# A change to a kernel

A Trainium2 kernel in raw Bass for eight cores. Each change is traced through the code before it is run; then its result is given, and at the end why.

## The inputs

From the reference program:

~~~python
kernel_name = 'mk_cond_seq_d2_seqx_r4_e12c2b'
~~~

The reference program's inputs, by name, type and shape, before any split over the cores:

~~~text
x: float32 [8, 512, 288]
cond_1152: float32 [8, 288]
L0_cond_W_qkv: float32 [288, 864]
L0_cond_b_qkv: float32 [864]
L0_cond_W_proj: float32 [288, 288]
L0_cond_b_proj: float32 [288]
L0_cond_W_fc1: float32 [288, 1152]
L0_cond_b_fc1: float32 [1152]
L0_cond_W_fc2: float32 [1152, 288]
L0_cond_b_fc2: float32 [288]
L0_cond_W_ada: float32 [288, 1728]
L0_cond_b_ada: float32 [1728]
L1_cond_ln1_w: float32 [288]
L1_cond_ln1_b: float32 [288]
L1_cond_wq: float32 [288, 288]
L1_cond_wk: float32 [288, 288]
L1_cond_wv: float32 [288, 288]
L1_cond_wo: float32 [288, 288]
L1_cond_wo_b: float32 [288]
L1_cond_ln2_w: float32 [288]
L1_cond_ln2_b: float32 [288]
L1_cond_fc1_w: float32 [288, 1152]
L1_cond_fc1_b: float32 [1152]
L1_cond_fc2_w: float32 [1152, 288]
L1_cond_fc2_b: float32 [288]
L1_cond_ada_w: float32 [288, 1728]
L1_cond_ada_b: float32 [1728]
~~~

## The kernel

This version passes the check below. Parts that the changes do not touch are left out, as marked.

~~~python
import numpy as np
import concourse.bass as bass
from concourse import mybir
from contextlib import ExitStack
F32 = mybir.dt.float32
F32R = mybir.dt.float32r
ALU = mybir.AluOpType
ACT = mybir.ActivationFunctionType
AX = mybir.AxisListType
CORES, LAYERS = 8, 2
TOK, C, HEADS = 512, 288, 16
HD = C // HEADS
FF = 4 * C
P = 128
TT = TOK // P
HALF = TOK // 2
HT = HALF // P
TAIL = C - 2 * P
CREP = 2 * P + 3 * TAIL
KT_TAIL = 3 * TAIL + 2
FT = FF // P
PAIRS = (FT + 1) // 2
HP = HEADS // 2
SIDE = 64
SLOTS = 3
Q_PARTS = (0, 0, 1)
K_PARTS = (0, 1, 0)
KS = SLOTS * HD
KM = KS + 2
QK_UNITS = (((0, 0, 6), (0, 6, 6)), ((0, 12, 4), (1, 12, 4)), ((1, 0, 6), (1, 6, 6)))
QK_RING = 2
STACKS = ((2, ((0, 0), (0, 1))), (2, ((0, 2), (1, 0))), (2, ((1, 1), (1, 2))), (1, ((0, 0), (0, 1))),
          (1, ((1, 0), (1, 1))), (0, ((0, 0), (0, 1))), (0, ((0, 2), (1, 0))), (0, ((1, 1), (1, 2))))
GROUP = 4
GROUPS = HEADS // GROUP
VW = HD + 1
VPAD = (HEADS - 1) * VW + 32
PER_PAIR = 4
PER_GROUP = 2 * GROUP
NS = 2 * GROUPS * PER_GROUP
AHEAD = 13
BLOCKS = NS // GROUP
MX_RING = 4
W_RING = 3
SCALE = float(HD) ** -0.5
EPS = (1e-6, 1e-5)
(W_QKV0, W_QKV1, W_QKV_TAIL, W_PROJ, W_PROJ_TAIL, W_FC1_0, W_FC1_1, W_FC1_TAIL,
 W_FC2_0, W_FC2_1, W_FC2_2) = range(11)
CHUNKS = 11
TAILS = (W_QKV_TAIL, W_PROJ_TAIL, W_FC1_TAIL)
GATED = {W_PROJ: 0, W_PROJ_TAIL: 0, W_FC2_0: 1, W_FC2_1: 1, W_FC2_2: 1}
FC2_TILES = {W_FC2_0: (0, 4), W_FC2_1: (4, 8), W_FC2_2: (8, 9)}
ADA_ROWS = ((0, 1), (3,), (4,))
ADA_GATE = (None, 2, 5)
def pair_heads(unit, tile, lp):
    which, first, _ = QK_UNITS[unit][tile]
    return which, first // 2 + lp
def stack_of(which, p):
    return next(e for e, (u, ab) in enumerate(STACKS) if any(pair_heads(u, *x) == (which, p) for x in ab))
def schedule():
# ... lines 61 to 69 left out
    for layer in range(LAYERS):
        at = attention_steps(layer)
        extra = {t: [] for t in range(-AHEAD, NS)}
        for off, step in first_half_rest(layer):
# ... lines 74 to 86 left out
        for off, step in early_half(layer):
# ... lines 88 to 96 left out
def layer_start(layer, chunk):
    return layer == 0 and chunk in (W_QKV0, W_QKV1)
def split_counts(layer, chunk):
    tails = sum(n in TAILS for n in range(chunk + 1))
    return (CHUNKS - len(TAILS)) * layer + chunk + 1 - tails, len(TAILS) * layer + tails
def pre_steps(layer, h):
    return [("ln", 0, layer, h), ("tr", 0, layer, h), ("mod", 0, layer, h), ("split", 0, layer, h)]
def sel_steps(layer, h, unit):
    return [("sel", layer, h, e) for e, (u, _) in enumerate(STACKS) if u == unit]
def qk_steps(layer, h):
    if h == 1:
        return [("qk", layer, h, 2), ("qk_out", layer, h, 2)] + sel_steps(layer, h, 2)
    return ([("qk", layer, h, 2), ("qk", layer, h, 1), ("qk_out", layer, h, 2)] + sel_steps(layer, h, 2)
            + [("qk_out", layer, h, 1), ("qk", layer, h, 0)] + sel_steps(layer, h, 1) + [("qk_out", layer, h, 0)]
            + sel_steps(layer, h, 0))
def first_half_rest(layer):
    at = [(-AHEAD, ("v", layer, HT)), (-AHEAD + 1, ("v_out", layer, HT)), (-AHEAD + 1, ("v", layer, HT + 1)),
          (-AHEAD + 2, ("v_out", layer, HT + 1))]
    t = -AHEAD + 3
    for u in (1, 0):
        at += [(t, ("qk", layer, 1, u)), (t + 1, ("qk_out", layer, 1, u))]
        t += 3
        for step in sel_steps(layer, 1, u):
            at.append((t, step))
            t += 2
    return at
def v_steps(layer, h):
    tiles = [HT * h + i for i in range(HT)]
    return [("v", layer, tt) for tt in tiles] + [("v_out", layer, tt) for tt in tiles]
def early_half(layer):
    at = [(0, ("tro", layer, 0)), (1, ("tro_hi", layer, 0)), (1, ("tro_lo", layer, 0)),
          (3, ("proj", layer, 0)), (4, ("proj", layer, 1)), (5, ("x1", layer, 0)), (6, ("x1", layer, 1)),
          (7, ("ln", 1, layer, 0)), (11, ("tr", 1, layer, 0)), (13, ("mod", 1, layer, 0)), (14, ("split", 1, layer, 0))]
    for u in range(PAIRS):
        at += [(16 + 2 * u, ("fc1", layer, 0, u)), (17 + 2 * u, ("fc1_out", layer, 0, u))]
    return at
def late_steps(layer):
    late = (HT, HT + 1)
# ... lines 135 to 162 left out
def attention_steps(layer):
    at = {t: [] for t in range(-AHEAD, NS + 8)}
    for t in range(-AHEAD, NS):
        if t >= 0:
            at[t].append(("s2", layer, t))
        s = t + AHEAD
        if s < NS:
            at[t].append(("s1", layer, s))
            if s % PER_PAIR == PER_PAIR - 1:
                m = s // PER_PAIR
                at[t + 1].append(("mx_hi", layer, m))
                at[t + 2].append(("mx_lo", layer, m))
                at[t + 3].append(("mx", layer, m))
                at[t + 4].append(("mx_out", layer, m))
    for n in range(BLOCKS):
        at[GROUP * n + 5 if n < BLOCKS - 1 else NS].append(("pv", layer, n))
        if n % 2:
            end = GROUP * n + 6 if n < BLOCKS - 1 else NS
            at[end].append(("o_out", layer, n // 2))
            at[end + 1].append(("ot", layer, n // 2))
            at[end + 2].append(("o_norm", layer, n // 2))
    return at
FIRST_LOADS = (W_PROJ, W_PROJ_TAIL, W_FC1_0)
LATER_WEIGHTS = (
    ((W_FC1_0, None, -10), (W_FC1_1, -11, -2), (W_FC1_TAIL, -11, 0), (W_FC2_0, -8, 8), (W_FC2_1, 2, 16), (W_FC2_2, 3, 24)),
    ((W_FC1_0, None, -12), (W_FC1_1, None, -8), (W_FC2_0, -10, 2), (W_FC2_1, -6, 10), (W_FC2_2, -6, 16)))
EARLY_AT = 38
ADA_AT = ((-8, ("ada_row", 1, 0)), (-7, ("ada_load", 1, 1)), (-6, ("ada_t", 1, 0)), (4, ("ada_gate", 1, 2)),
          (5, ("ada_row", 1, 1)), (6, ("ada_load", 1, 2)), (7, ("ada_t", 1, 1)), (16, ("ada_row", 1, 2)),
          (17, ("ada_gate", 1, 5)), (18, ("ada_t", 1, 2)), (19, ("b2_gate", 1)))
STEPS = schedule()
NBANK = 8
S1_BANKS, S2_BANKS, PV_BANK, LIN_BANKS = (0, 1, 2), (3, 4), 5, (6, 7)
WIDE_BANKS = (6, 7, 0, 1, 2, 3, 4)
BANK = {}
# ... lines 198 to 200 left out
    def add(ring, *unit):
        n = turn.get(ring, 0)
        turn[ring] = n + 1
        b = ring[n % len(ring)]
        BANK[unit] = (b, had[b])
        had[b] += 1
# ... lines 207 to 224 left out
        elif s[0] in ("qk", "sel", "v", "proj", "fc1", "fc2", "ot", "mx", "ada_row", "ada_t", "ada_gate"):
            add(lin, *s)
bank_units()
def two_layers(nc, x_in, cond, mask_in, ident_in, W, out):
    ctx = ExitStack()
    with ctx:
        def sb(name, shape, dt=F32):
            return ctx.enter_context(nc.sbuf_tensor(name, list(shape), dt))
        def sem(name):
            return ctx.enter_context(nc.semaphore(name))
        def sems(name, count):
            return [sem(f"{name}{n}") for n in range(count)]
        w_qkv = sb("w_qkv", (P, 5, 3 * C), F32R)
        w_proj = sb("w_proj", (P, 5, C), F32R)
        w_fc1 = sb("w_fc1", (P, 5, FF), F32R)
        w_fc2 = sb("w_fc2", (P, 2, FT, C), F32R)
        w_stage = sb("w_stage", (P, W_RING, FF))
        q_stack = sb("q_stack", (P, HP, TOK), F32R)
        k_stack = sb("k_stack", (P, HP, TOK), F32R)
        qk_hi = sb("qk_hi", (P, QK_RING, 2, HALF), F32R)
        qk_lo = sb("qk_lo", (P, QK_RING, 2, HALF), F32R)
        sel = sb("sel", (P, 2, 2, 3, P), F32R)
        v_sb = sb("v_sb", (P, TT, VPAD))
        probs = sb("probs", (P, 2, GROUP, TOK))
        o_sb = sb("o_sb", (P, HALF))
        on = sb("on", (P, HT, CREP))
        osum = sb("osum", (P, HT, GROUP, 1))
        hid = sb("hid", (P, 2, FT, HALF), F32R)
        uf = sb("uf", (P, FT * HALF))
        hact = [sb("hpre", (P, 5, HALF), F32R), sb("hpost", (P, 5, HALF), F32R)]
# ... lines 255 to 270 left out
        def ada_buf(layer, pair):
            return ada_bufs[2 if layer else pair]
        csil = sb("csil", (P, 4, 3))
        csil_bc = sb("csil_bc", (P, 3, P))
        ada_rows = hf[0:2 * 32, :, :].rearrange("p k n -> p (k n)")[:, 0:CREP]
        mod_a = sb("mod_a", (P, LAYERS, 2, 3))
        mod_b = sb("mod_b", (P, LAYERS, 2, 3))
        mod_t = sb("mod_t", (P, 3))
        ln_wb = sb("ln_wb", (P, 4, 3))
        gate = sb("gate", (P, LAYERS, 2, C))
        gate_b2 = sb("gate_b2", (P, LAYERS, C))
        ps_bank = [ctx.enter_context(nc.psum_tensor(f"ps{n}", [P, TOK], F32)) for n in range(NBANK)]
        bank_done, bank_free = sems("bank_done", NBANK), sems("bank_free", NBANK)
        const_in, lomask_in, cond_in, x_in_sem, ln_in = sem("const_in"), sem("lomask_in"), sem("cond_in"), sems("x_in", 2), sem("ln_in")
        zeroed, v_ones, sel_step, sel_set, qk_ones = sem("zeroed"), sem("v_ones"), sem("sel_step"), sem("sel_set"), sem("qk_ones")
        cond_exp, cond_step, ada_in, b2_in = sem("cond_exp"), sem("cond_step"), sems("ada_in", 3), sem("b2_in")
        ada_step, gate_ready = sem("ada_step"), sem("gate_ready")
        w_in, w_gated, w_high, w_low = sems("w_in", W_RING), sem("w_gated"), sem("w_high"), sem("w_low")
        w_tail_step, w_tail = sem("w_tail_step"), sem("w_tail")
        ln_step, rstd_done, xn_ready = sems("ln_step", 2), sems("rstd_done", 2), sems("xn_ready", 2)
        mod_done, hi_done, lo_done = sems("mod_done", 2), sems("hi_done", 2), sems("lo_done", 2)
        qkh_done = sem("qkh_done")
        mx_hi, mx_lo, mx_in = sem("mx_hi"), sem("mx_lo"), sems("mx_in", MX_RING)
        pv_half = sem("pv_half")
        osum_done, on_ready, tro_hi = sem("osum_done"), sem("on_ready"), sem("tro_hi")
        gb_done, gelu_done = sem("gb_done"), sem("gelu_done")
        hid_hi, hid_lo_dve, hid_lo_pool = sem("hid_hi"), sem("hid_lo_dve"), sem("hid_lo_pool")
        stored = sem("stored")
        def wait(eng, s, value):
            if value > 0:
                eng.wait_ge(s, value)
        def bank_to_fill(eng, *unit):
            b, n = BANK[unit]
            wait(eng, bank_free[b], n)
            return ps_bank[b], bank_done[b]
        def bank_filled(eng, *unit):
            b, n = BANK[unit]
            eng.wait_ge(bank_done[b], n + 1)
            return ps_bank[b], bank_free[b]
        def taken_out(eng, *unit):
            b, n = BANK[unit]
            eng.wait_ge(bank_free[b], n + 1)
        def qk_use(layer, h, u):
            units = [s for s in STEPS if s[0] == "qk"]
            return units.index(("qk", layer, h, u))
        def qk_unit_before(n):
            return [s for s in STEPS if s[0] == "qk"][n][1:]
        def last_stack(layer, h, u):
            return ("sel", layer, h, max(e for e, (v, _) in enumerate(STACKS) if v == u))
        def ln_before(n, layer, h):
            norms = [s[1:] for s in STEPS if s[0] == "ln"]
            at = norms.index((n, layer, h))
            return norms[at - 1] if at else None
        def pair_no(layer, m):
            return NS // PER_PAIR * layer + m
        def pv_read(eng, layer, n):
            if n % 2 == 0:
                eng.wait_ge(pv_half, BLOCKS // 2 * layer + n // 2 + 1)
            else:
                bank_filled(eng, "pv", layer, n // 2)
        def weights_ready(eng, layer, chunk):
            main, tail = split_counts(layer, chunk)
            eng.wait_ge(w_low, main)
            eng.wait_ge(w_tail, tail)
        def chunk_dmas(layer, chunk):
            w = W[layer]
            if chunk in (W_QKV0, W_QKV1, W_QKV_TAIL):
                parts, bias = w["qkv"], w["b_qkv"]
            elif chunk in (W_PROJ, W_PROJ_TAIL):
                parts, bias = [w["proj"]], w["b_proj"]
            elif chunk in (W_FC1_0, W_FC1_1, W_FC1_TAIL):
                parts, bias = [w["fc1"]], w["b_fc1"]
            else:
# ... lines 344 to 360 left out
        def chunk_in(layer, chunk):
            n = CHUNKS * layer + chunk
            loads = sum(len(chunk_dmas(*divmod(m, CHUNKS))) for m in range(n + 1) if m % W_RING == n % W_RING)
            return w_in[n % W_RING], 16 * loads
        def stage(layer, chunk):
            return w_stage[:, (CHUNKS * layer + chunk) % W_RING, :]
        def qkv_over(eng):
            for tt in range(TT):
                taken_out(eng, "v", 0, tt)
            for h in range(2):
                for u in range(len(QK_UNITS)):
                    taken_out(eng, "qk", 0, h, u)
        block = ctx.enter_context(nc.Block())
        @block.sync
        def _(sp):
            sp.wait_ge(zeroed, 1)
            sp.dma_start(csil[:, 0, 0:2], cond[0, 0:2 * P].rearrange("(k p) -> p k", p=P), allow_slow_non_contiguous=True).then_inc(cond_in, 16)
            sp.dma_start(csil[0:TAIL, 0, 2:3], cond[0, 2 * P:C].rearrange("(p o) -> p o", o=1)).then_inc(cond_in, 16)
            def load_ada(layer, pair):
                cols = slice(2 * C * pair, 2 * C * (pair + 1))
                w, b, buf, landed = W[layer]["ada"], W[layer]["b_ada"], ada_buf(layer, pair), ada_in[2 if layer else pair]
                if layer == 1:
                    before = (0, 2) if pair == 0 else (1, pair - 1)
                    taken_out(sp, "ada_row", *before)
                    if ADA_GATE[before[1]] is not None:
                        taken_out(sp, "ada_gate", before[0], ADA_GATE[before[1]])
                sp.dma_start(buf[:, 0:2, :], w[0:2 * P, cols].rearrange("(k p) n -> p k n", p=P)).then_inc(landed, 16)
                sp.dma_start(buf[0:TAIL, 2, :], w[2 * P:C, cols]).then_inc(landed, 16)
                sp.dma_start(buf[TAIL:TAIL + 1, 2, :], b[cols].rearrange("(o n) -> o n", o=1)).then_inc(landed, 16)
            def load_b2(layer):
                sp.dma_start(gate_b2[:, layer, :], W[layer]["b_fc2"].rearrange("(o n) -> o n", o=1).to_broadcast([P, C])).then_inc(b2_in, 16)
            def load_chunk(layer, chunk):
                n = CHUNKS * layer + chunk
                if n >= W_RING:
                    main, tail = split_counts(*divmod(n - W_RING, CHUNKS))
                    wait(sp, w_low, main)
                    wait(sp, w_tail, tail)
                for cols, rows, src in chunk_dmas(layer, chunk):
                    dst = w_stage[rows, n % W_RING, cols]
                    if src.shape[0] > P:
                        dst, src = dst.rearrange("p (k n) -> p k n", n=C), src.rearrange("(k p) n -> p k n", p=P)
                    sp.dma_start(dst, src).then_inc(w_in[n % W_RING], 16)
            def load_x(h):
                sp.dma_start(x[:, HT * h:HT * (h + 1), :],
                             x_in[0, HALF * h:HALF * (h + 1), :].rearrange("(t p) n -> p t n", p=P)).then_inc(x_in_sem[h], 16)
            for step in STEPS:
                kind, args = step[0], step[1:]
                if kind == "ada_c":
                    load_x(0)
                    sp.dma_start(ident[:, :], ident_in).then_inc(const_in, 16)
                elif kind == "consts":
                    sp.dma_start(lomask[:, :], mask_in).then_inc(lomask_in, 16)
                    load_x(1)
                elif kind == "ada_load":
                    load_ada(*args)
                elif kind == "b2_load":
                    load_b2(0)
                    load_b2(1)
                    sp.wait_ge(zeroed, 2)
                    for n, v in enumerate(W[1]["ln"]):
                        sp.dma_start(ln_wb[:, n, 0:2], v[0:2 * P].rearrange("(k p) -> p k", p=P), allow_slow_non_contiguous=True).then_inc(ln_in, 16)
                        for r in range(3):
                            sp.dma_start(ln_wb[TAIL * r:TAIL * (r + 1), n, 2:3], v[2 * P:C].rearrange("(p o) -> p o", o=1)).then_inc(ln_in, 16)
                elif kind == "w_load":
                    load_chunk(*args)
                elif kind == "mx_out":
                    layer, m = args
                    r, h, p = pair_no(layer, m) % MX_RING, m // HP, m % HP
                    taken_out(sp, "mx", layer, m)
                    for i in range(2):
                        sp.dma_start(q_stack[SIDE * i + KS:SIDE * i + KM, p, HALF * h:HALF * (h + 1)].bitcast(F32),
                                     mx_rows[2 * i:2 * i + 2, r, :].bitcast(F32)).then_inc(mx_in[r], 16)
                elif kind == "x2" and args[0] == LAYERS - 1:
                    tt = args[1]
                    taken_out(sp, "fc2", LAYERS - 1, tt)
                    sp.dma_start(out[0, P * tt:P * (tt + 1), :], x[:, tt, :]).then_inc(stored, 16)
            sp.wait_ge(stored, 16 * TT)
        @block.tensor
        def _(pe):
            mm, tr = nc.tensor.matmul, nc.tensor.transpose
            pairs = [(0, 0), (1, 1), (2, 0), (3, 1), (0, 2), (1, 3)]
            def split_products(ps, left, right):
                for i, (a, w) in enumerate(pairs):
                    mm(ps, left(a if left.acts else w), right(w if left.acts else a), start=(i == 0), stop=False)
                return mm(ps, left(4), right(4), start=False, stop=True)
            class Acts:
                def __init__(self, kind, tok):
                    self.tile, self.tok, self.acts = hact[kind], tok, True
                def __call__(self, k):
                    return self.tile[0:P if k < 4 else KT_TAIL, k, self.tok]
            class Weights:
                def __init__(self, tile, cols):
                    self.tile, self.cols, self.acts = tile, cols, False
                def __call__(self, k):
                    return self.tile[0:P if k < 4 else KT_TAIL, k, self.cols]
            def transposes(src, main, tail):
                ps, done = bank_to_fill(pe, *main)
                for f in range(2):
                    for i in range(HT):
                        last = tr(ps[:, HALF * f + P * i:HALF * f + P * (i + 1)], src[:, i, P * f:P * (f + 1)], ident[:, :])
                last.then_inc(done, 1)
                ps, done = bank_to_fill(pe, *tail)
                for i in range(HT):
                    last = tr(ps[0:3 * TAIL, P * i:P * (i + 1)], src[:, i, 2 * P:CREP], ident[:, :])
                last.then_inc(done, 1)
            pe.wait_ge(const_in, 16)
            for step in STEPS:
                kind, args = step[0], step[1:]
                if kind == "ada_row":
# ... lines 470 to 475 left out
                    for k in range(3):
                        rows = P if k < 2 else TAIL + 1
                        for j, ch in enumerate(ADA_ROWS[pair]):
                            b0 = C * (ch % 2)
                            last = mm(ps[32 * j:32 * (j + 1), 0:C], csil_bc[0:rows, k, 0:32], buf[0:rows, k, b0:b0 + C],
                                      start=(k == 0), stop=(k == 2))
                    last.then_inc(done, 1)
                elif kind == "ada_gate":
                    layer, ch = args
# ... lines 485 to 488 left out
                    for k in range(3):
                        rows = P if k < 2 else TAIL + 1
                        last = mm(ps[:, 0:C], csil_bc[0:rows, k, :], buf[0:rows, k, b0:b0 + C], start=(k == 0), stop=(k == 2))
                    last.then_inc(done, 1)
                elif kind == "ada_t":
                    layer, pair = args
# ... lines 495 to 497 left out
                    for f in range(2):
                        tr(ps[:, 64 * f:64 * f + n], ada_rows[0:n, P * f:P * (f + 1)], ident[0:n, 0:n])
                    tr(ps[0:3 * TAIL, 128:128 + n], ada_rows[0:n, 2 * P:CREP], ident[0:n, 0:n]).then_inc(done, 1)
                elif kind == "tr":
                    n, layer, h = args
                    pe.wait_ge(xn_ready[n], 2 * layer + h + 1)
                    transposes(xn, ("tr_main",) + args, ("tr_tail",) + args)
                elif kind == "qk":
# ... lines 506 to 509 left out
                    for b, (which, first, heads) in enumerate(QK_UNITS[u]):
                        c0, rows = C * which + HD * first, HD * heads
                        last = split_products(ps[0:rows, HALF * b:HALF * (b + 1)], Weights(w_qkv, slice(c0, c0 + rows)),
                                              Acts(0, slice(0, HALF)))
                    last.then_inc(done, 1)
                elif kind == "sel":
                    layer, h, e = args
                    u, both = STACKS[e]
                    r = qk_use(layer, h, u) % QK_RING
                    pe.wait_ge(sel_set, 1)
                    taken_out(pe, "qk", layer, h, u)
                    ps, done = bank_to_fill(pe, *step)
                    for b, (tile, lp) in enumerate(both):
# ... lines 523 to 525 left out
                        last = mm(half, sel[:, which, 1, lp, :], qk_lo[:, r, tile, :], start=False, stop=True)
                    last.then_inc(done, 1)
                elif kind == "v":
                    layer, tt = args
                    ps, done = bank_to_fill(pe, *step)
                    pe.wait_ge(lo_done[0], 2 * (2 * layer + tt // HT + 1))
                    weights_ready(pe, layer, W_QKV_TAIL)
                    split_products(ps[:, 0:C], Acts(0, slice(P * (tt % HT), P * (tt % HT + 1))),
                                   Weights(w_qkv, slice(2 * C, 3 * C))).then_inc(done, 1)
                elif kind == "s1":
                    layer, s = args
                    h, p, qt, i = s // 32, s // 4 % HP, s // 2 % 2, s % 2
                    if s % PER_PAIR == 0:
                        taken_out(pe, "sel", layer, 0, stack_of(1, p))
                        taken_out(pe, "sel", layer, 1, stack_of(1, p))
                        taken_out(pe, "sel", layer, h, stack_of(0, p))
                    ps, done = bank_to_fill(pe, *step)
                    rows, q0 = slice(SIDE * i, SIDE * i + KS), HALF * h + P * qt
                    mm(ps[:, :], q_stack[rows, p, q0:q0 + P], k_stack[rows, p, :], start=True, stop=True).then_inc(done, 1)
                elif kind == "mx":
                    layer, m = args
                    r = pair_no(layer, m) % MX_RING
                    pe.wait_ge(mx_lo, pair_no(layer, m) + 1)
                    ps, done = bank_to_fill(pe, *step)
                    for qt in range(2):
                        last = tr(ps[0:4, P * qt:P * (qt + 1)], mx_part[:, r, qt, :, :].rearrange("p i a -> p (i a)").bitcast(F32), ident[:, :])
                    last.then_inc(done, 1)
                elif kind == "s2":
                    layer, t = args
                    h, g, kk, j = t // 32, t // 8 % 4, t // 4 % 2, t % 4
                    p, i = 2 * g + j // 2, j % 2
                    if kk == 0 and i == 0:
                        no = pair_no(layer, HP * h + p)
                        pe.wait_ge(mx_in[no % MX_RING], 32 * (no // MX_RING + 1))
                    ps, done = bank_to_fill(pe, *step)
                    rows = slice(SIDE * i, SIDE * i + KM)
                    for a in range(2):
                        kt = 2 * kk + a
                        last = mm(ps[:, HALF * a:HALF * (a + 1)], k_stack[rows, p, P * kt:P * (kt + 1)],
                                  q_stack[rows, p, HALF * h:HALF * (h + 1)], start=True, stop=True)
                    last.then_inc(done, 1)
                elif kind == "pv":
                    layer, n = args
                    g, kk = n // 2, n % 2
                    if n == 0:
                        for tt in range(TT):
                            taken_out(pe, "v", layer, tt)
                        pe.wait_ge(v_ones, 2)
                    for t in (GROUP * n + GROUP - 2, GROUP * n + GROUP - 1):
                        taken_out(pe, "s2", layer, t)
                    if kk == 0:
                        bank_to_fill(pe, "pv", layer, g)
# ... lines 578 to 585 left out
                elif kind == "ot":
# ... lines 587 to 589 left out
                    for i in range(HT):
                        last = tr(ps[:, P * i:P * (i + 1)], o_sb[:, P * i:P * (i + 1)], ident[:, :])
                    last.then_inc(done, 1)
                elif kind == "tro":
                    layer, h = args
                    pe.wait_ge(on_ready, 2 * layer + h + 1)
                    transposes(on, ("tro_main",) + args, ("tro_tail",) + args)
                elif kind == "proj":
# ... lines 598 to 602 left out
                    split_products(ps[:, 0:C], Acts(1, slice(P * (tt % HT), P * (tt % HT + 1))),
                                   Weights(w_proj, slice(0, C))).then_inc(done, 1)
                elif kind == "fc1":
                    layer, h, u = args
# ... lines 607 to 609 left out
                    for f in range(2 * u, min(2 * u + 2, FT)):
                        last = split_products(ps[:, HALF * (f % 2):HALF * (f % 2 + 1)], Weights(w_fc1, slice(P * f, P * (f + 1))),
                                              Acts(1, slice(0, HALF)))
                    last.then_inc(done, 1)
                elif kind == "fc2":
                    layer, tt = args
# ... lines 616 to 618 left out
                    for c in range(3):
# ... lines 620 to 623 left out
                        for f in range(3 * c, 3 * c + 3):
                            for a, w in ((0, 0), (1, 0), (0, 1)):
                                last = mm(ps[:, 0:C], hid[:, a, f, P * i:P * (i + 1)], w_fc2[:, w, f, :],
                                          start=(f == 0 and a == 0 and w == 0), stop=(f == FT - 1 and w == 1))
                    last.then_inc(done, 1)
        @block.scalar
        def _(act):
            fn = nc.scalar.activation
            gelu = (ACT.Gelu_apprx_tanh, ACT.Gelu)
            for step in STEPS:
                kind, args = step[0], step[1:]
                if kind == "ada_c":
                    act.wait_ge(cond_in, 32)
                    fn(csil[:, 1, :], csil[:, 0, :], ACT.Exp, scale=-1.0).then_inc(cond_exp, 1)
                elif kind == "ada_row":
                    layer, pair = args
# ... lines 640 to 646 left out
                    fn(ada_rows[0:n, 2 * P:CREP].rearrange("p (r n) -> p r n", n=TAIL),
                       ps[0:n, None, 2 * P:C].to_broadcast([n, 3, TAIL]), ACT.Copy).then_inc(free, 1)
                elif kind == "ada_gate":
                    layer, ch = args
                    ps, free = bank_filled(act, *step)
                    fn(gate[:, layer, ch // 3, :], ps[:, 0:C], ACT.Copy).then_inc(free, 1)
                elif kind == "w_split" and layer_start(*args):
                    layer, chunk = args
                    act.wait_ge(*chunk_in(layer, chunk))
                    fn(w_qkv[:, chunk, :], stage(layer, chunk)[:, 0:3 * C], ACT.Copy).then_inc(w_high, 1)
                elif kind == "mod":
                    n, layer, h = args
# ... lines 659 to 677 left out
                elif kind == "qk_out":
                    layer, h, u = args
                    n = qk_use(layer, h, u)
                    rows = HD * QK_UNITS[u][0][2]
                    act.wait_ge(qk_ones, 1)
                    if n >= QK_RING:
                        bank_filled(act, *last_stack(*qk_unit_before(n - QK_RING)))
                    ps, _ = bank_filled(act, "qk", layer, h, u)
                    fn(qk_hi[0:rows, n % QK_RING, :, :].rearrange("p b n -> p (b n)"), ps[0:rows, :], ACT.Copy).then_inc(qkh_done, 1)
                elif kind == "sel" and args[2] % 2 == 0:
                    layer, h, e = args
                    u, both = STACKS[e]
                    which, p = pair_heads(u, *both[0])
                    if layer:
                        taken_out(act, "s2", layer - 1, NS - 1)
                        bank_filled(act, "s2", layer - 1, NS - 1)
                    ps, free = bank_filled(act, *step)
                    fn((q_stack, k_stack)[which][:, p:p + 2, HALF * h:HALF * (h + 1)],
                       ps[:, :].rearrange("p (b n) -> p b n", b=2), ACT.Copy).then_inc(free, 1)
                elif kind == "v_out":
                    layer, tt = args
                    if tt == 0:
                        act.wait_ge(v_ones, 2)
                    if layer:
                        pv_read(act, layer - 1, BLOCKS - 1)
                    ps, free = bank_filled(act, "v", layer, tt)
                    fn(v_sb[:, tt, 0:HEADS * VW].rearrange("p (h d) -> p h d", d=VW)[:, :, 0:HD],
                       ps[:, 0:C].rearrange("p (h d) -> p h d", d=HD), ACT.Copy).then_inc(free, 1)
                elif kind == "mx_hi":
                    layer, m = args
                    no = pair_no(layer, m)
                    taken_out(act, "s1", layer, PER_PAIR * m + PER_PAIR - 1)
                    fn(mx_part[:, no % MX_RING, :, :, 0], mx[:, no % MX_RING, :, :], ACT.Copy).then_inc(mx_hi, 1)
                elif kind == "mx_out":
                    layer, m = args
# ... lines 713 to 716 left out
                    ps, free = bank_filled(act, "mx", layer, m)
                    fn(mx_rows[:, no % MX_RING, :], ps[0:4, 0:HALF], ACT.Copy).then_inc(free, 1)
                elif kind == "s2":
                    layer, t = args
                    n = t // GROUP
                    ps, free = bank_filled(act, *step)
                    if t % GROUP == 0:
# ... lines 724 to 727 left out
                        else:
                            taken_out(act, "ada_row", 0, n)
                            if n:
                                taken_out(act, "ada_gate", 0, 2)
                    fn(probs[:, n % 2, t % GROUP, :], ps[:, :], ACT.Exp, scale=SCALE).then_inc(free, 1)
                elif kind == "o_out":
                    layer, g = args
                    G = 2 * GROUPS * layer + g
                    ps, free = bank_filled(act, "pv", layer, g)
                    if G:
                        bank_filled(act, "ot", *divmod(G - 1, 2 * GROUPS))
                    fn(o_sb[:, :], ps[:, 0:HALF], ACT.Copy).then_inc(free, 1)
                elif kind == "tro_hi":
                    layer, h = args
                    ps, _ = bank_filled(act, "tro_main", layer, h)
                    fn(hact[1][:, 0:2, :].rearrange("p f n -> p (f n)"), ps[:, :], ACT.Copy).then_inc(tro_hi, 1)
                    ps, _ = bank_filled(act, "tro_tail", layer, h)
                    fn(hact[1][0:3 * TAIL, 4, :], ps[0:3 * TAIL, 0:HALF], ACT.Copy).then_inc(tro_hi, 1)
                elif kind == "fc1_out":
                    layer, h, u = args
                    H = 2 * layer + h
# ... lines 749 to 756 left out
                    size = HALF * (min(2 * u + 2, FT) - 2 * u)
                    fn(uf[:, TOK * u:TOK * u + size], ps[:, 0:size], gelu[layer] if h else ACT.Copy).then_inc(free, 1)
                elif kind == "gelu" and args[1] == 0:
                    layer, h = args
# ... lines 761 to 766 left out
        def _(dve):
# ... lines 768 to 777 left out
            def norm(n, layer, h):
                H = 2 * layer + h
# ... lines 780 to 807 left out
            for step in STEPS:
# ... lines 809 to 842 left out
                elif kind == "w_split" and args[1] in TAILS:
# ... lines 844 to 856 left out
                    if chunk in GATED:
                        dve.wait_ge(gate_ready, layer + 1)
                        v.tensor_tensor(raw, raw, gate[0:rows, layer, 0, :], ALU.mult).then_inc(w_tail_step, 1)
                        dve.wait_ge(w_tail_step, 4 * layer + 2)
                    if rows < KT_TAIL:
                        v.memset(dst[3 * TAIL:KT_TAIL, 4, 0:cols].bitcast(F32), 0.0)
                    v.tensor_copy(dst[0:rows, 4, 0:cols], raw).then_inc(w_tail_step, 1)
                    dve.wait_ge(w_tail_step, 4 * layer + (1, 3, 4)[TAILS.index(chunk)])
                    stacked = dst[0:rows, 4, 0:cols]
# ... lines 866 to 869 left out
                elif kind == "split":
                    n, layer, h = args
                    H = 2 * layer + h
# ... lines 873 to 889 left out
                    layer, h, u = args
                    n = qk_use(layer, h, u)
                    rows = HD * QK_UNITS[u][0][2]
                    ps, free = bank_filled(dve, "qk", layer, h, u)
                    dve.wait_ge(qkh_done, n + 1)
                    v.tensor_tensor(qk_lo[0:rows, n % QK_RING, :, :].rearrange("p b n -> p (b n)"), ps[0:rows, :],
                                    qk_hi[0:rows, n % QK_RING, :, :].rearrange("p b n -> p (b n)").bitcast(F32),
                                    ALU.subtract).then_inc(free, 1)
                elif kind == "sel" and args[2] % 2:
                    layer, h, e = args
                    u, both = STACKS[e]
                    which, p = pair_heads(u, *both[0])
                    if layer:
                        bank_filled(dve, "s2", layer - 1, NS - 1)
                    ps, free = bank_filled(dve, *step)
                    v.tensor_copy((q_stack, k_stack)[which][:, p:p + 2, HALF * h:HALF * (h + 1)],
                                  ps[:, :].rearrange("p (b n) -> p b n", b=2)).then_inc(free, 1)
                elif kind == "s1":
                    layer, s = args
                    m, qt, i = s // PER_PAIR, s // 2 % 2, s % 2
                    no = pair_no(layer, m)
                    ps, free = bank_filled(dve, *step)
                    if s % PER_PAIR == 0:
                        wait(dve, mx_lo, no - MX_RING + 1)
                    v.tensor_reduce(mx[:, no % MX_RING, qt, i:i + 1], ps[:, :], AX.X, ALU.max, negate=True).then_inc(free, 1)
                elif kind == "mx_lo":
                    layer, m = args
                    no = pair_no(layer, m)
                    r = no % MX_RING
# ... lines 919 to 940 left out
                elif kind == "tro_lo":
                    layer, h = args
                    H = 2 * layer + h
# ... lines 944 to 957 left out
                elif kind == "hsplit":
                    layer, h, c = args
                    H = 2 * layer + h
# ... lines 961 to 973 left out
        def _(pool):
            g = nc.gpsimd
            g.memset(qk_hi[:, :, :, :].bitcast(F32), 1.0)
            g.memset(qk_lo[:, :, :, :].bitcast(F32), 0.0).then_inc(qk_ones, 1)
            g.memset(sel[:, :, :, :, :].bitcast(F32), 0.0).then_inc(sel_step, 1)
            pool.wait_ge(sel_step, 1)
            pool.wait_ge(const_in, 16)
            ident_pairs = ident[:, 0:6 * HD].rearrange("p (l i d) -> p l i d", l=3, i=2)
            for which, parts in enumerate((Q_PARTS, K_PARTS)):
                for slot, part in enumerate(parts):
                    last = g.tensor_copy(sel[:, which, part, :, :].rearrange("p l (i c) -> p l i c", c=SIDE)[:, :, :, HD * slot:HD * (slot + 1)],
                                         ident_pairs)
            g.tensor_copy(sel[:, 1, 0, :, :].rearrange("p l (i c) -> p l i c", c=SIDE)[:, :, :, KS:KM],
                          ident[:, None, None, P - 1:P].to_broadcast([P, 3, 2, 2])).then_inc(sel_set, 1)
            for step in STEPS:
                kind, args = step[0], step[1:]
                if kind == "b2_gate":
                    layer = args[0]
                    taken_out(pool, "ada_gate", layer, 2)
                    taken_out(pool, "ada_gate", layer, 5)
                    pool.wait_ge(b2_in, 32)
                    g.tensor_tensor(gate_b2[:, layer, :], gate_b2[:, layer, :], gate[:, layer, 1, :], ALU.mult).then_inc(gate_ready, 1)
                elif kind == "w_split" and args[1] not in TAILS:
                    layer, chunk = args
                    main = split_counts(layer, chunk)[0]
                    pool.wait_ge(*chunk_in(layer, chunk))
                    raw = stage(layer, chunk)
                    if layer and chunk == W_QKV0:
# ... lines 1002 to 1020 left out
                    if chunk in GATED:
                        pool.wait_ge(gate_ready, layer + 1)
                        gates = gate[:, layer, GATED[chunk]:GATED[chunk] + 1, :].to_broadcast(list(raw.shape))
                        g.tensor_tensor(raw, raw, gates, ALU.mult).then_inc(w_gated, 1)
                        pool.wait_ge(w_gated, 4 * layer + (W_PROJ, W_FC2_0, W_FC2_1, W_FC2_2).index(chunk) + 1)
                    if not layer_start(layer, chunk):
                        g.tensor_copy(high, raw).then_inc(w_high, 1)
                    pool.wait_ge(w_high, main)
                    g.tensor_tensor(low, raw, high.bitcast(F32), ALU.subtract).then_inc(w_low, 1)
                elif kind == "ln":
                    n, layer, h = args
                    pool.wait_ge(ln_step[n], 3 * (2 * layer + h + 1))
                    g.tensor_tensor(rstd[:, n, :], veps[:, n, :], neghalf[:, :], ALU.pow).then_inc(rstd_done[n], 1)
                elif kind == "split" and args[0] == 1:
                    n, layer, h = args
                    pool.wait_ge(xn_ready[1], 2 * layer + h + 1)
                    pool.wait_ge(gate_ready, layer + 1)
                    half = x[:, HT * h:HT * (h + 1), :]
                    g.tensor_tensor(half, half, gate_b2[:, layer:layer + 1, :].to_broadcast([P, HT, C]), ALU.add).then_inc(gb_done, 1)
                elif kind == "hsplit" and args[2] == 1:
                    layer, h, c = args
                    pool.wait_ge(hid_hi, 3 * (2 * layer + h) + c + 1)
                    part = uf[:, 3 * HALF * c:3 * HALF * (c + 1)].rearrange("p (f n) -> p f n", n=HALF)
                    high, low = (hid[:, a, 3 * c:3 * c + 3, :] for a in range(2))
                    g.tensor_tensor(low, part, high.bitcast(F32), ALU.subtract).then_inc(hid_lo_pool, 1)
_INS = ['x', 'cond_1152', 'L0_cond_W_qkv', 'L0_cond_b_qkv', 'L0_cond_W_proj', 'L0_cond_b_proj', 'L0_cond_W_fc1',
# ... lines 1047 to 1050 left out
def kernel(**inputs):
# ... lines 1052 to 1057 left out
    def give(name, a, split=False):
        for core, arrays in enumerate(cores):
            arrays[name] = _np.ascontiguousarray(a[core:core + 1] if split else a)
        shape, kind = cores[0][name].shape, _mybir.dt.from_np(cores[0][name].dtype)
        ap[name] = nc.dram_tensor(name, shape, kind, kind="ExternalInput").ap()
# ... lines 1063 to 1069 left out
    out = nc.dram_tensor("out_dram", (1, TOK, C), _mybir.dt.float32, kind="ExternalOutput").ap()
# ... lines 1071 to 1084 left out
~~~

## The check

Each version is built for the chip and then run in the instruction-level simulator with its race detector on. The run must end, and the outputs must be finite and agree with the reference within bounds. A version can fail by a data race, a semaphore race, a deadlock, NaN or inf, wrong values, a read of memory that it has not written, or a refusal by the build. The simulator fills memory that was never written with NaN and refuses most reads of bytes that still belong to an earlier tile. The race detector takes semaphore waits and drains, with what follows from them, as order. Queue order serves between TensorE's matmuls and transposes, except in the row-tile case below; on another engine it does not order a compute instruction's write after an earlier compute instruction's read, whatever the distance. It also counts as data races, when nothing orders them, two engines on one PSUM bank and 32-partition quadrant, reads included; two matmuls from different row tiles of one tiling mode into one bank and quadrant; and two Pool instructions in which different Q7 cores both read or both write the same 16 partitions, the cores being counted from each operand's start partition. A wait on an engine's compute instruction covers its earlier compute instructions. Most reads of SBUF or PSUM bytes last written under another tensor's name are refused, padding included.

## Change 1, to the kernel above

~~~diff
--- before.py
+++ after.py
@@ -116,10 +116,10 @@
     for u in (1, 0):
         at += [(t, ("qk", layer, 1, u)), (t + 1, ("qk_out", layer, 1, u))]
         t += 3
-        for step in sel_steps(layer, 1, u):
-            at.append((t, step))
+        if u:
+            at.append((t, ("sel", layer, 1, 4)))
             t += 2
-    return at
+    return at + [(PER_GROUP * g + PER_GROUP + 1, ("sel", layer, 1, e)) for g, e in enumerate((5, 6, 7, 3))]
 def v_steps(layer, h):
     tiles = [HT * h + i for i in range(HT)]
     return [("v", layer, tt) for tt in tiles] + [("v_out", layer, tt) for tt in tiles]
@@ -239,7 +239,7 @@
         w_fc1 = sb("w_fc1", (P, 5, FF), F32R)
         w_fc2 = sb("w_fc2", (P, 2, FT, C), F32R)
         w_stage = sb("w_stage", (P, W_RING, FF))
-        q_stack = sb("q_stack", (P, HP, TOK), F32R)
+        q_stack = sb("q_stack", (P, 2, HP, HALF), F32R)
         k_stack = sb("k_stack", (P, HP, TOK), F32R)
         qk_hi = sb("qk_hi", (P, QK_RING, 2, HALF), F32R)
         qk_lo = sb("qk_lo", (P, QK_RING, 2, HALF), F32R)
@@ -282,7 +282,7 @@
         ps_bank = [ctx.enter_context(nc.psum_tensor(f"ps{n}", [P, TOK], F32)) for n in range(NBANK)]
         bank_done, bank_free = sems("bank_done", NBANK), sems("bank_free", NBANK)
         const_in, lomask_in, cond_in, x_in_sem, ln_in = sem("const_in"), sem("lomask_in"), sem("cond_in"), sems("x_in", 2), sem("ln_in")
-        zeroed, v_ones, sel_step, sel_set, qk_ones = sem("zeroed"), sem("v_ones"), sem("sel_step"), sem("sel_set"), sem("qk_ones")
+        zeroed, v_ones, sel_step, sel_set, qk_ones, q_zeroed = sem("zeroed"), sem("v_ones"), sem("sel_step"), sem("sel_set"), sem("qk_ones"), sem("q_zeroed")
         cond_exp, cond_step, ada_in, b2_in = sem("cond_exp"), sem("cond_step"), sems("ada_in", 3), sem("b2_in")
         ada_step, gate_ready = sem("ada_step"), sem("gate_ready")
         w_in, w_gated, w_high, w_low = sems("w_in", W_RING), sem("w_gated"), sem("w_high"), sem("w_low")
@@ -328,6 +328,11 @@
                 eng.wait_ge(pv_half, BLOCKS // 2 * layer + n // 2 + 1)
             else:
                 bank_filled(eng, "pv", layer, n // 2)
+        def q_over(eng, layer, h, which, p):
+            if h and not which:
+                bank_filled(eng, "s2", layer, PER_GROUP * (p // 2) + PER_GROUP - 1)
+            elif layer and (which or not h):
+                bank_filled(eng, "s2", layer - 1, NS - 1)
         def weights_ready(eng, layer, chunk):
             main, tail = split_counts(layer, chunk)
             eng.wait_ge(w_low, main)
@@ -428,7 +433,7 @@
                     r, h, p = pair_no(layer, m) % MX_RING, m // HP, m % HP
                     taken_out(sp, "mx", layer, m)
                     for i in range(2):
-                        sp.dma_start(q_stack[SIDE * i + KS:SIDE * i + KM, p, HALF * h:HALF * (h + 1)].bitcast(F32),
+                        sp.dma_start(q_stack[SIDE * i + KS:SIDE * i + KM, i, p, :].bitcast(F32),
                                      mx_rows[2 * i:2 * i + 2, r, :].bitcast(F32)).then_inc(mx_in[r], 16)
                 elif kind == "x2" and args[0] == LAYERS - 1:
                     tt = args[1]
@@ -539,9 +544,11 @@
                         taken_out(pe, "sel", layer, 0, stack_of(1, p))
                         taken_out(pe, "sel", layer, 1, stack_of(1, p))
                         taken_out(pe, "sel", layer, h, stack_of(0, p))
-                    ps, done = bank_to_fill(pe, *step)
-                    rows, q0 = slice(SIDE * i, SIDE * i + KS), HALF * h + P * qt
-                    mm(ps[:, :], q_stack[rows, p, q0:q0 + P], k_stack[rows, p, :], start=True, stop=True).then_inc(done, 1)
+                        if s == 0 and layer == 0:
+                            pe.wait_ge(q_zeroed, 2)
+                    ps, done = bank_to_fill(pe, *step)
+                    q0 = P * qt
+                    mm(ps[:, :], q_stack[:, i, p, q0:q0 + P], k_stack[:, p, :], start=True, stop=True).then_inc(done, 1)
                 elif kind == "mx":
                     layer, m = args
                     r = pair_no(layer, m) % MX_RING
@@ -558,11 +565,10 @@
                         no = pair_no(layer, HP * h + p)
                         pe.wait_ge(mx_in[no % MX_RING], 32 * (no // MX_RING + 1))
                     ps, done = bank_to_fill(pe, *step)
-                    rows = slice(SIDE * i, SIDE * i + KM)
                     for a in range(2):
                         kt = 2 * kk + a
-                        last = mm(ps[:, HALF * a:HALF * (a + 1)], k_stack[rows, p, P * kt:P * (kt + 1)],
-                                  q_stack[rows, p, HALF * h:HALF * (h + 1)], start=True, stop=True)
+                        last = mm(ps[:, HALF * a:HALF * (a + 1)], k_stack[:, p, P * kt:P * (kt + 1)],
+                                  q_stack[:, i, p, :], start=True, stop=True)
                     last.then_inc(done, 1)
                 elif kind == "pv":
                     layer, n = args
@@ -688,12 +694,16 @@
                     layer, h, e = args
                     u, both = STACKS[e]
                     which, p = pair_heads(u, *both[0])
-                    if layer:
-                        taken_out(act, "s2", layer - 1, NS - 1)
-                        bank_filled(act, "s2", layer - 1, NS - 1)
+                    q_over(act, layer, h, which, p)
                     ps, free = bank_filled(act, *step)
-                    fn((q_stack, k_stack)[which][:, p:p + 2, HALF * h:HALF * (h + 1)],
-                       ps[:, :].rearrange("p (b n) -> p b n", b=2), ACT.Copy).then_inc(free, 1)
+                    both_sides = ps[:, :].rearrange("p (b n) -> p b n", b=2)
+                    if which:
+                        fn(k_stack[:, p:p + 2, HALF * h:HALF * (h + 1)], both_sides, ACT.Copy).then_inc(free, 1)
+                    else:
+                        for i in range(2):
+                            rows = slice(SIDE * i, SIDE * (i + 1))
+                            last = fn(q_stack[rows, i, p:p + 2, :], both_sides[rows, :, :], ACT.Copy)
+                        last.then_inc(free, 1)
                 elif kind == "v_out":
                     layer, tt = args
                     if tt == 0:
@@ -899,11 +909,16 @@
                     layer, h, e = args
                     u, both = STACKS[e]
                     which, p = pair_heads(u, *both[0])
-                    if layer:
-                        bank_filled(dve, "s2", layer - 1, NS - 1)
+                    q_over(dve, layer, h, which, p)
                     ps, free = bank_filled(dve, *step)
-                    v.tensor_copy((q_stack, k_stack)[which][:, p:p + 2, HALF * h:HALF * (h + 1)],
-                                  ps[:, :].rearrange("p (b n) -> p b n", b=2)).then_inc(free, 1)
+                    both_sides = ps[:, :].rearrange("p (b n) -> p b n", b=2)
+                    if which:
+                        v.tensor_copy(k_stack[:, p:p + 2, HALF * h:HALF * (h + 1)], both_sides).then_inc(free, 1)
+                    else:
+                        for i in range(2):
+                            rows = slice(SIDE * i, SIDE * (i + 1))
+                            last = v.tensor_copy(q_stack[rows, i, p:p + 2, :], both_sides[rows, :, :])
+                        last.then_inc(free, 1)
                 elif kind == "s1":
                     layer, s = args
                     m, qt, i = s // PER_PAIR, s // 2 % 2, s % 2
@@ -985,6 +1000,10 @@
                                          ident_pairs)
             g.tensor_copy(sel[:, 1, 0, :, :].rearrange("p l (i c) -> p l i c", c=SIDE)[:, :, :, KS:KM],
                           ident[:, None, None, P - 1:P].to_broadcast([P, 3, 2, 2])).then_inc(sel_set, 1)
+            pool.wait_ge(sel_set, 1)
+            for i in range(2):
+                g.memset(q_stack[SIDE * (1 - i):SIDE * (2 - i), i, :, :].bitcast(F32), 0.0).then_inc(q_zeroed, 1)
+                pool.wait_ge(q_zeroed, i + 1)
             for step in STEPS:
                 kind, args = step[0], step[1:]
                 if kind == "b2_gate":
~~~

### Trace

1. The diff, hunk by hunk.
 - `first_half_rest`: for half 1, only k stack 4 stays early (after u=1). Q stacks 5, 6, 7, 3 move to offsets 9, 17, 25, 33.
 - `q_stack` becomes (P, 2, HP, HALF): side, pair, one half.
 - New semaphore `q_zeroed`.
 - New `q_over` replaces the old layer waits. ACT also loses `taken_out(act, "s2", layer - 1, NS - 1)`.
 - SP writes the max rows to `q_stack[..., i, p, :]`.
 - s1 and s2 contract over all 128 rows.
 - `sel` evacuation on ACT and DVE: a q stack takes two copies, one per side.
 - Pool clears the opposite side's rows, twice.

2. Space and operands. 2*8*256 = 4096 words per partition, the same as 8*512. Each q copy reads PSUM rows 64i to 64i+63 and writes the same SBUF rows, [64, 2, 256] on both sides. The matmuls have K=128, M=128, N=512 (s1) or two times N=256 (s2), one bank each. These are legal.

3. Are all 128 rows written before s1? q side i, rows 64i..64i+63: `sel` copies the full 64 rows, and rows past KS=54 come out zero, because `sel[:, 0]` has only three slots of 18. The opposite rows come from the memsets, and `pe.wait_ge(q_zeroed, 2)` precedes s=0 of layer 0. k rows are all copied; rows 54 and 55 are ones. In s1 these meet q zeros, since `mx_out`'s DMA for the pair follows mx, which follows s1. In s2 they meet the max rows. The opposite side contributes zero. The arithmetic holds.

4. Pool memsets. `pool.wait_ge(sel_set, 1)` covers the earlier Pool work, and each memset is waited for before the next. Different cores counted from partition 64 and partition 0 are therefore separated.

5. Reuse of q by half 1. Stack 5 gives p=0,1; 6 gives 2,3; 7 gives 4,5; 3 gives 6,7. `PER_GROUP * (p // 2) + PER_GROUP - 1` gives s2 steps 7, 15, 23, 31, the last readers of each group in half 0. PE had waited for `mx_in` there, so the half-0 DMA writes are ordered too. s1 of half 1 for p=0,2,4,6 comes at t=19, 27, 35, 43, after 9, 17, 25, 33. Layer 1 half 0 waits for s2 of NS-1. The dropped `taken_out` concerned ACT's own probs copy and guards neither stack.

6. Does the `qk_hi` ring survive? Unit (0,1,1) is number 4, slot 0. The overwriter, number 6, waits through `last_stack` for e=4, which now runs before e=3. But ACT also waits for bank_filled of qk number 6, and PE issues that after layer 0's half-0 MLP, so after t=33. With completion covering earlier PE work, e=3 is covered.

7. Bank ring for the moved steps. `sel`, `mx`, `ot`, `ada_gate` all call `add(lin, ...)`. During attention banks 0-5 belong to s1, s2 and pv, so lin is `LIN_BANKS = (6, 7)`, alternating. Where does a third unit arrive while two are held? mx: s=4m+3, t=4m-10, so mx is at 4m-7 and mx_out at 4m-6. That puts mx at t=9, 17, 25, 33, exactly the new sel times, each held to the next t.
 - t=9: mx takes bank X, sel e=5 takes Y, and DVE empties sel in the same step. ACT runs mx_out at 10, and ot comes at 11. This closes.
 - t=25 and 33: the same two units, and nothing else from `ADA_AT`. This closes.
 - t=17, layer 0: `ADA_AT` has `(17, ("ada_gate", 1, 5))`. Three lin units fall in one step: mx with m=6, sel e=6, ada_gate.

8. Following t=17 with the attention steps first in a step. Fills: mx in X, the first extra in Y, the second extra in X. The second extra's `bank_to_fill` waits for `bank_free[X]` from mx m=6. That increment is on ACT, in `mx_out` at t=18. ACT at t=17 must first pass both extras: `sel` with e=6 (`args[2] % 2 == 0`) and `ada_gate`, each through `bank_filled(act, *step)`. PE waits for ACT's mx_out, and ACT waits for PE's fill. The order of the two extras does not matter, as both are consumed on ACT.

9. Is the order within a step as assumed? The body of `schedule` is partly left out. Test the opposite, extras first, against the passing kernel. `EARLY_AT = 38` fits `early_half`: o_norm of half 0 is at 36, and 38+25 = 63 = NS-1. Then proj 0 is at 41 beside mx m=12, proj 1 at 42, and x1 at 43. With extras first: proj 0 takes A, mx takes B, and proj 1 at 42 needs A, freed by x1 at 43. x1's code is left out; if it runs on DVE, DVE's s1 of t=42 sits before x1 and needs PE's s1, which would be queued behind proj 1, so the old kernel would hang. With attention first, mx takes A, proj 0 takes B, mx_out at 42 frees A, and proj 1 proceeds. The passing version thus points to attention steps first. An `ADA_AT` insertion ahead of the attention steps would escape, and that line is not printed.

10. Did the old version meet this? Its half-1 sel steps were at -7, -5, 0, 2, 4. ada_gate at 4 sat beside sel e=7 with no mx, and at 17 ada_gate shared the step with mx only. At 17 no more than two were held, so the third unit there is new.

11. Remaining places. The SP DMA for half 1 follows mx, hence s1, hence sel's free. The two-copy evacuations increment once on the last copy, which covers the first. No race was found.

12. Weighing. Data flow, zeros and ordering hold. The fault is a circular wait at t=17 of layer 0: mx holds one lin bank, and sel e=6 and ada_gate both need ACT before ACT can reach mx_out. It rests on the inferred order within a step, which the passing version supports. The forecast is a deadlock.

Verdict before the run: it deadlocks (chance of passing: 24 in 100).

### Result

The version deadlocked.

~~~text
DeadlockException: Deadlock detected!
simulate(): machine quiescent with 21 timeline(s) still parked — deadlock:
  Core 0: PE waits for ACT, ACT waits for PE.
  Core 0: PE is stuck at I-863 (Matmult, kernel.py:496): bank_free7 (Sem115) is 13 and must be >= 14. ACT I-3187 (Activation, kernel.py:658) would add 1, but ACT is stuck at it; 46 more instructions would add to it.
  Core 0: ACT is stuck at I-3187 (Activation, kernel.py:658): bank_done7 (Sem107) is 14 and must be >= 15. PE I-865 (Matmult, kernel.py:496) would add 1, but comes 2 instructions after I-863, where PE is stuck; 45 more instructions would add to it.
  Core 0: SP is stuck at I-157 (DMACopy, kernel.py:436): bank_free7 (Sem115) is 13 and must be >= 14. ACT I
~~~

## Trying a fix

Steps 7 and 8 found this. At t=17, mx m=6 holds bank 7; line 496 is the `ada_gate` fill, needing `bank_free7` 14, and line 658 its ACT evacuation, needing `bank_done7` 15. ACT's `mx_out` lies behind. Moving the gate to t=18 leaves the new stack schedule whole.

~~~diff
--- before.py
+++ after.py
@@ -190,5 +190,5 @@
 ADA_AT = ((-8, ("ada_row", 1, 0)), (-7, ("ada_load", 1, 1)), (-6, ("ada_t", 1, 0)), (4, ("ada_gate", 1, 2)),
           (5, ("ada_row", 1, 1)), (6, ("ada_load", 1, 2)), (7, ("ada_t", 1, 1)), (16, ("ada_row", 1, 2)),
-          (17, ("ada_gate", 1, 5)), (18, ("ada_t", 1, 2)), (19, ("b2_gate", 1)))
+          (18, ("ada_gate", 1, 5)), (18, ("ada_t", 1, 2)), (19, ("b2_gate", 1)))
 STEPS = schedule()
 NBANK = 8
~~~

At t=18 ACT reaches `mx_out` before the gate, so bank 7 comes free; `ada_t` then takes bank 6, which the stack's copy freed. `ot` and `b2_gate` follow at 19. The number and ring order of fills stay the same. The risk is a second fault hidden by this deadlock in the stacks' reuse or in left-out lines; the waits traced for these hold, so a pass is likely. Chance of passing: 83 in 100.

The patched version passed the check.

The run confirms that nothing else fails the check once `ada_gate` fills at t=18; the patched version was not run on a chip. The patch cures the fault and keeps the whole change. It gives up starting the gate row beside mx m=6. That `mx_out` precedes the extras at t=18 rests on the left-out body of `schedule`. Moving only sel e=6 to t=18, well before its first use at t=27, would likely serve too, untested.

## Why change 1 failed

The rule is the code's: `bank_to_fill` waits for every earlier emptying of its bank, and `LIN_BANKS` has two banks, so a third unit in one step needs the first one emptied. In the first kernel only mx and `ada_gate` shared that step, one bank each. A chip would hang too: engines run their streams in order and no semaphore would move.

The trace in hindsight. The forecast was right. Steps 7 and 8 decided it. The counts recheck: mx at 4m−7, sel at 9, 17, 25, 33, old sel at −7, −5, 0, 2, 4, and 38+25=63. Step 9 rested on the left-out body of `schedule` and `x1`, and the result bears out the order, though not the engine of `x1`: ACT stopped at `ada_gate` with mx's bank still held, as attention-first order gives. Step 6 used the unprinted place of qk number 6; the patched version keeps the moved stacks, and its pass shows no fault there.

To carry over. When a step moves in a static schedule over a two-bank ring, list every unit filled in the same step or still held from an earlier one, including side tables such as `ADA_AT`. Check that the copy that empties the first unit does not stand, on its own engine or through others, behind anything that waits for the third fill.
